# A change to a kernel

A Trainium2 kernel in raw Bass. Each change is traced through the code before it is run; then its result is given, and at the end why.

## The inputs

From the reference program:

~~~python
kernel_name = 'mk_adaln_d2_jaxref_r8_a68f01'
~~~

The reference program's inputs, by name, type and shape:

~~~text
L0_attn_embedded: float32 [1, 2048, 128]
L0_attn_Wq: float32 [128, 128]
L0_attn_bq: float32 [128]
L0_attn_Wk: float32 [128, 128]
L0_attn_bk: float32 [128]
L0_attn_Wv: float32 [128, 128]
L0_attn_bv: float32 [128]
L0_attn_gamma: float32 [128]
L0_attn_beta: float32 [128]
L0_ffn_ln1_w: float32 [128]
L0_ffn_ln2_w: float32 [128]
L0_ffn_wqkv: float32 [192, 128]
L0_ffn_wo: float32 [128, 128]
L0_ffn_gate_w: float32 [8, 128]
L0_ffn_w13: float32 [8, 512, 128]
L0_ffn_w2: float32 [8, 128, 256]
L0_c: float32 [1, 128]
L0_wmod: float32 [128, 768]
L1_attn_qw: float32 [128, 128]
L1_attn_kw: float32 [128, 128]
L1_attn_vw: float32 [128, 128]
L1_attn_ow: float32 [128, 128]
L1_ffn_wqkv: float32 [2, 128, 1536]
L1_ffn_q_scale: float32 [2, 64]
L1_ffn_k_scale: float32 [2, 64]
L1_ffn_wo: float32 [2, 512, 128]
L1_ffn_ln_g: float32 [2, 128]
L1_ffn_ln_b: float32 [2, 128]
L1_ffn_w1: float32 [2, 128, 682]
L1_ffn_b1: float32 [2, 682]
L1_ffn_w2: float32 [2, 341, 128]
L1_ffn_b2: float32 [2, 128]
L1_c: float32 [1, 128]
L1_wmod: float32 [128, 768]
~~~

## The kernel

This version passes the check below. Parts that the changes do not touch are left out, as marked.

~~~python
from contextlib import ExitStack
import concourse.bass as bass
from concourse import mybir
F32 = mybir.dt.float32
BF16 = mybir.dt.bfloat16
F32R = mybir.dt.float32r
I32 = mybir.dt.int32
ACT = mybir.ActivationFunctionType
ALU = mybir.AluOpType
AX = mybir.AxisListType
P = 128
S = 2048
NT = S // P
BANK = 512
NC = S // BANK
NH = 16
HD = P // NH
NPIECE = 3
HIGH = -4096
PROD = 4 * HD
# ... lines 21 to 27 stand in the diff
NPROBS = 3
VW = HD + 1
PART = S * NH // P
NE, FF = 8, 256
LH, LD = 8, 64
INNER = LH * LD
NPAIR = LH // 2
WINDOW = 64
KEYS = P + WINDOW
HID = int(P * 4 * 2 / 3)
LN_EPS = 1e-5
NEG = -1e30
def chunk(c):
    return slice(c * BANK, (c + 1) * BANK)
def bank(psum, n, wide=1):
    return psum[:, n * BANK:(n + wide) * BANK]
def load_inputs(nc, psum, x, x_T, ident, loads):
    with ExitStack() as ctx:
        x_tok = ctx.enter_context(nc.sbuf_tensor("x_tok", [P, NT, P], F32))
        turned = [bank(psum, c) for c in range(NC)]
        x_in = ctx.enter_context(nc.semaphore("x_in"))
        loaded = ctx.enter_context(nc.semaphore("loaded"))
        turned_full = ctx.enter_context(nc.semaphore("turned_full"))
        x_done = ctx.enter_context(nc.semaphore("x_done"))
        block = ctx.enter_context(nc.Block())
        here, there = loads[0::2], loads[1::2]
        @block.sync
        def _(sp):
            sp.dma_start(x_tok[:, :, :], x[0].rearrange("(t p) f -> p t f", p=P)).then_inc(x_in, 16)
            sp.dma_start(ident[0], ident[1]).then_inc(x_in, 16)
            for to, source in here:
                sp.dma_start(to, source).then_inc(loaded, 16)
            sp.wait_ge(loaded, 16 * len(loads))
        @block.scalar
        def _(act):
            for to, source in there:
                act.dma_start(to, source).then_inc(loaded, 16)
        @block.tensor
        def _(pe):
            pe.wait_ge(x_in, 32)
            for t in range(NT):
                m = nc.tensor.transpose(turned[t // 4][:, t % 4 * P:(t % 4 + 1) * P], x_tok[:, t, :], ident[0])
                if t % 4 == 3:
                    m.then_inc(turned_full, 1)
        @block.vector
        def _(dve):
            for c in range(NC):
                dve.wait_ge(turned_full, c + 1)
                nc.vector.tensor_copy(x_T[:, chunk(c)], turned[c][:, :]).then_inc(x_done, 1)
# ... lines 77 to 83 left out
        block = ctx.enter_context(nc.Block())
        @block.tensor
        def _(pe):
            for t in range(NT):
                m = nc.tensor.transpose(turned[t // 4][:, t % 4 * P:(t % 4 + 1) * P], x_T[:, t * P:(t + 1) * P], ident)
                if t % 4 == 3:
                    m.then_inc(turned_full, 1)
        @block.vector
        def _(dve):
            for c in range(NC):
                dve.wait_ge(turned_full, c + 1)
                nc.vector.tensor_copy(x_tok[:, 4 * c:4 * c + 4, :], turned[c][:, :].rearrange("p (t f) -> p t f", f=P)).then_inc(tok_done, 1)
        @block.sync
        def _(sp):
            for c in range(NC):
                sp.wait_ge(tok_done, c + 1)
                sp.dma_start(out[0, c * BANK:(c + 1) * BANK, :].rearrange("(t p) f -> p t f", p=P),
                             x_tok[:, 4 * c:4 * c + 4, :]).then_inc(stored, 16)
            sp.wait_ge(stored, 16 * NC)
# ... lines 103 to 112 left out
        block = ctx.enter_context(nc.Block())
        @block.scalar
        def _(act):
            for l, (c, _) in enumerate(layers):
                nc.scalar.activation(c_silu[:, l:l + 1], c, ACT.Silu).then_inc(silu_done, 1)
        @block.tensor
        def _(pe):
            for l, (_, wmod) in enumerate(layers):
                pe.wait_ge(silu_done, l + 1)
                for n in range(6):
                    m = nc.tensor.matmul(mod_ps[:, l, n // 3, n % 3:n % 3 + 1], wmod[:, n * P:(n + 1) * P],
                                         c_silu[:, l:l + 1], start=True, stop=True)
            m.then_inc(mod_full, 1)
# ... lines 126 to 139 left out
def norm(nc, psum, name, src_T, out_T, averages, eps, scale, shift=None, add_to=None):
    centred = shift is not None
    centring, mean_rows, first_rows = averages[:, 0:P], averages[:, P:P + 32], averages[:, 2 * P:3 * P]
    with ExitStack() as ctx:
        sb = lambda n, s: ctx.enter_context(nc.sbuf_tensor(f"{name}_{n}", s, F32))
# ... lines 145 to 149 left out
        sem = lambda n: ctx.enter_context(nc.semaphore(f"{name}_{n}"))
# ... lines 151 to 159 left out
        block = ctx.enter_context(nc.Block())
        @block.tensor
        def _(pe):
            if centred:
                for c in range(NC):
                    nc.tensor.matmul(less_mean[c], centring, src_T[:, chunk(c)], start=True, stop=True).then_inc(mean_off, 1)
            pe.wait_ge(square_done, NC)
            for c in range(NC):
                last = nc.tensor.matmul(var[32 * c:32 * c + 32, :], mean_rows, square[:, chunk(c)], start=True, stop=True)
            last.then_inc(var_full, 1)
            pe.wait_ge(inv_done, 1)
            for c in range(NC):
                rows = slice(32 * c, 32 * c + 32)
                nc.tensor.matmul(spread[c], first_rows[rows, :], inv[rows, :], start=True, stop=True).then_inc(spread_full, 1)
        @block.scalar
        def _(act):
            for c in range(NC):
                if centred:
                    act.wait_ge(mean_off, c + 1)
                nc.scalar.activation(square[:, chunk(c)], less_mean[c] if centred else src_T[:, chunk(c)], ACT.Square).then_inc(square_done, 1)
            act.wait_ge(eps_set, 1)
            act.wait_ge(var_full, 1)
            nc.scalar.activation(std[:, :], var, ACT.Sqrt, bias=eps_col[:, :]).then_inc(std_done, 1)
            if centred and add_to is None:
                for c in range(NC):
                    act.wait_ge(scaled_done, c + 1)
                    nc.scalar.activation(out_T[:, chunk(c)], scaled[:, chunk(c)], ACT.Identity, bias=shift)
# ... lines 187 to 204 left out
def project(nc, psum, name, h_T, wq, wk, wv, q_dram, k_dram, v_aug, bias=None, rope=None):
    NB = 3
    with ExitStack() as ctx:
        raw = [[bank(psum, 2 * b + n) for n in range(2)] for b in range(2)]
        v_ps = [bank(psum, 4 + b) for b in range(2)]
        sb = lambda n: ctx.enter_context(nc.sbuf_tensor(f"{name}_{n}", [P, NB, BANK], F32))
        full, turn = sb("full"), sb("turn")
        piece = ctx.enter_context(nc.sbuf_tensor(f"{name}_piece", [P, NB, 2, BANK], F32))
        sem = lambda n: ctx.enter_context(nc.semaphore(f"{name}_{n}"))
# ... lines 214 to 222 left out
        block = ctx.enter_context(nc.Block())
# ... lines 224 to 240 left out
        def _(dve):
# ... lines 242 to 247 left out
            for n, (c, i) in enumerate(work):
                to, ps = full[:, n % NB, :], raw[n % 2]
# ... lines 250 to 265 left out
            for c in range(NC):
                dve.wait_ge(v_full, c + 1)
                to = v_aug[:, 4 * c:4 * c + 4, :, 0:HD]
# ... lines 269 to 275 left out
        def _(pool):
            for n in range(len(work)):
                pool.wait_ge(high_done, n + 1)
                nc.gpsimd.tensor_tensor(piece[:, n % NB, 1, :], full[:, n % NB, :], piece[:, n % NB, 0, :], ALU.subtract).then_inc(low_done, 1)
        @block.sync
        def _(sp):
            for n, (c, i) in enumerate(work):
                sp.wait_ge(low_done, n + 1)
                to = k_dram[:, :, chunk(c)] if i else q_dram[:, c]
                sp.dma_start(to.rearrange("n p s -> p n s"),
                             piece[:, n % NB, :, :]).then_inc(stored[n % NB], 16)
            for b in range(NB):
                sp.wait_ge(stored[b], 16 * len(work[b::NB]))
def divide_by_sums(nc, psum, name, z_T, den, den_rows, x_T, ident, wo=None, gate=None):
    with ExitStack() as ctx:
# ... lines 291 to 294 left out
        sem = lambda n: ctx.enter_context(nc.semaphore(f"{name}_{n}"))
# ... lines 296 to 301 left out
        block = ctx.enter_context(nc.Block())
        @block.tensor
        def _(pe):
            pe.wait_ge(inv_done, 1)
            for part in range(S // PART):
                c, at = divmod(part * PART, BANK)
# ... lines 308 to 314 left out
            else:
                pe.wait_ge(z_done, NC)
# ... lines 317 to 321 left out
                pe.wait_ge(regroup_done, NC)
# ... lines 323 to 327 left out
        def _(dve):
# ... lines 329 to 337 left out
            for c in range(NC):
                dve.wait_ge(out_full, c + 1)
                if wo is not None:
                    nc.vector.scalar_tensor_tensor(x_T[:, chunk(c)], back[c], gate, x_T[:, chunk(c)], ALU.mult, ALU.add)
                else:
                    nc.vector.tensor_tensor(z_T[:, chunk(c)], x_T[:, chunk(c)], front[c], ALU.add)
class Plan:
# ... lines 345 to 353 stand in the diff
        tiles = [[(u, qt, pr, kc, i) for qt in range(4) for pr in range(2) for kc in range(c + 1 if causal else NC) for i in range(2)]
                 for u, (g, c) in enumerate(self.units)]
        self.stream = []
        self.turn_at = []
        self.done_at = []
        for u, mine in enumerate(tiles):
            for n, tile in enumerate(mine):
                if u > 0 and n == BEHIND:
                    self.turn_at.append(len(self.stream))
                    self.stream.append((u - 1,))
                self.stream.append(tile)
            self.done_at.append(len(self.stream))
# ... lines 366 to 371 stand in the diff
    def width(self, qt, c, kc):
        return (qt + 1) * P if self.causal and kc == c else BANK
    def from_column(self, u, kb):
        return max(0, kb - 4 * self.units[u][1]) * P if self.causal else 0
    def on_diagonal(self, u, kb):
        return kb // 4 == self.units[u][1]
def attention(nc, psum, name, causal, scale, q_dram, k_dram, v_aug, z_dram, z_T, den, x_T, ident, mask=None):
    plan = Plan(causal)
    units, steps, stream = plan.units, plan.steps, plan.stream
    NU, NS = len(units), len(steps)
# ... lines 382 to 388 stand in the diff
        neg_max = [sb(f"neg_max{b}", [P, 2, 8]) for b in range(2)]
# ... lines 390 to 410 stand in the diff
        neg_done = sem("neg_done")
        high_done = sem("high_done")
        low_done = sem("low_done")
        st_full = sem("st_full")
        st_free = sem("st_free")
# ... lines 416 to 419 left out
        QIN, KIN, MIN_, ZOUT = 16 * 4, 16 * 4, 16 * 2, 16 * 4
        diagonals = [s for s, (u, kb) in enumerate(steps) if plan.on_diagonal(u, kb)]
        diag_number = {s: n for n, s in enumerate(diagonals)}
        block = ctx.enter_context(nc.Block())
        @block.sync
        def _(sp):
            def set_ones(b):
                for i in range(2):
                    row = 64 * i + PROD
                    sp.dma_start(k_rows[b][row:row + 2, :, :].rearrange("n p s -> n (p s)"), ones[:, :]).then_inc(ones_in[b], 16)
            def zero_max(u):
# ... lines 431 to 442 stand in the diff
                    for a in range(2):
                        rows = slice(64 * i + 16 * a, 64 * i + 16 * a + 16)
                        piece = q_dram[a, c].rearrange("(g i d p) s -> g i d (p s)", g=NG, i=2, p=2)[g, i]
                        sp.dma_start(q_rows[u % NQ][rows, :, :].rearrange("r p s -> r (p s)"),
                                     piece.unsqueeze(0).to_broadcast([2, HD, 2 * BANK])).then_inc(q_in[u % NQ], 16)
            def put_max(u):
                sp.wait_ge(ring_free, plan.turn_at[u] + 1)
                for i in range(2):
                    row, at = 64 * i + PROD, i * 16
                    sp.dma_start(q_rows[u % NQ][row:row + 2, :, :].rearrange("o p (t q) -> o (p t) q", q=P),
                                 max_rows[u % 2][at:at + 16, :]).then_inc(m_in[u % NQ], 16)
# ... lines 454 to 457 left out
                    h = 4 * g + j
                    sp.dma_start(z_dram[h * (HD + 1):(h + 1) * (HD + 1), chunk(c)], z_sb[u % 2][32 * j:32 * j + HD + 1, :]).then_inc(z_out[u % 2], 16)
            load_k(0)
            sp.wait_ge(fill_set, 2)
            set_ones(0)
            load_q(2)
            zero_max(2)
            put_max(0)
            load_q(3)
            zero_max(3)
            for u, (g, c) in enumerate(units):
# ... lines 469 to 486 stand in the diff
            of_heads = z_dram.rearrange("(h r) s -> h r s", r=HD + 1)
            for n in range(4):
                some = slice(n * NH // 4, (n + 1) * NH // 4)
                sp.dma_start(z_T[n * P // 4:(n + 1) * P // 4, :], of_heads[some, 0:HD, :]).then_inc(z_in, 16)
# ... lines 491 to 493 left out
        def _(pool):
            for s, (u, kb) in enumerate(steps):
                if plan.on_diagonal(u, kb):
                    at = kb % 4 * P
                    for pr in range(2):
                        mine = probs[s % NPROBS][:, pr, :, at:at + P]
                        pool.wait_ge(st_free, 2 * s + pr + 1)
# ... lines 501 to 503 left out
                        else:
                            n = diag_number[s]
                            if n >= 2 and pr == 0:
                                pool.wait_ge(pv_done, diagonals[n - 2] + 1)
                            nc.gpsimd.affine_select(diag[n % 2][:, pr, :, :], mine, [[0, 2], [-1, P]], ALU.is_ge, 0.0, base=0,
                                                    channel_multiplier=1).then_inc(diag_done, 1)
        @block.vector
# ... lines 511 to 517 stand in the diff
                nc.vector.memset(one_only[:, HD:HD + 1], 1.0).then_inc(v_set, 1)
            def negate(u):
                dve.wait_ge(ring_free, plan.done_at[u])
                parts = units[u][1] + 1 if causal else NC
                nc.vector.tensor_reduce(neg_max[u % 2][:, :, :].rearrange("p i x -> p (i x)"), part_max[u % 2][:, :, 0:parts],
                                        AX.X, ALU.max, negate=True).then_inc(neg_done, 1)
# ... lines 524 to 530 left out
                                        ALU.subtract).then_inc(low_done, 1)
            for e, (u, *tile) in enumerate(stream):
                dve.wait_ge(ring_full, e + 1)
                if tile:
                    qt, pr, kc, i = tile
# ... lines 536 to 550 stand in the diff
                            negate(before)
                        if e == plan.done_at[before] + 1:
                            high(before)
                        if e == plan.done_at[before] + 2:
# ... lines 555 to 560 left out
        def _(act):
            for u in range(2):
                g, c = units[u]
                for i in range(2):
                    for a in range(2):
                        rows = slice(64 * i + 16 * a, 64 * i + 16 * a + 16)
# ... lines 567 to 571 left out
                for i in range(2):
                    row = 64 * i + PROD
                    act.dma_start(q_rows[u][row:row + 2, :, :].rearrange("n p s -> n (p s)"), zeros[:, :]).then_inc(zeros_in[u], 16)
            def take_z(u):
                act.wait_ge(pv_done, plan.first_step[u + 1])
                if u >= 2:
                    act.wait_ge(z_out[u % 2], ZOUT * (u // 2))
                nc.scalar.activation(z_sb[u % 2][:, :], z_ps[:, :], ACT.Copy).then_inc(z_free, 1)
            for s, (u, kb) in enumerate(steps):
                at = plan.from_column(u, kb)
                if s >= NPROBS:
# ... lines 583 to 629 stand in the diff
                u, kb = steps[s]
# ... lines 631 to 637 stand in the diff
                pe.wait_ge(st_free, 2 * s + 2)
                if plan.on_diagonal(u, kb):
                    pe.wait_ge(diag_done, 2 * diag_number[s] + 2)
                heads = [(j, 4 * units[u][0] + j, probs[s % NPROBS][:, j // 2, j % 2, :]) for j in range(4)]
                rows = lambda j: slice(32 * j, 32 * j + VW)
                middle = BANK if causal else min(BANK, max(0, kb - 4 * units[u][1]) * P)
                if middle < BANK:
                    for j, h, p in heads:
                        m = nc.tensor.matmul(z_ps[rows(j), middle:BANK], one_only[:, :], p[:, middle:BANK], start=first, stop=last,
                                             skip_group_check=True)
                if middle > at:
                    for j, h, p in heads:
                        m = nc.tensor.matmul(z_ps[rows(j), at:middle], v_aug[:, kb, h, :], p[:, at:middle], start=first, stop=last,
                                             skip_group_check=True)
                if not causal and plan.on_diagonal(u, kb):
                    n = diag_number[s] % 2
                    for j, h, p in heads:
# ... lines 655 to 679 stand in the diff
    with ExitStack() as ctx:
        sb = lambda n, d=F32: ctx.enter_context(nc.sbuf_tensor(f"route_{n}", [P, NT, NE], d))
        logits, is_top, order, taken, left = sb("logits"), sb("is_top"), sb("order"), [sb("first"), sb("second")], sb("left")
        share = sb("share")
        col = lambda n: ctx.enter_context(nc.sbuf_tensor(f"route_{n}", [P, NT], F32))
        top, best, gap, odds, total, w1, w2 = [col("top1"), col("top2")], col("best"), col("gap"), col("odds"), col("total"), col("w1"), col("w2")
# ... lines 686 to 688 left out
        logits_full = ctx.enter_context(nc.semaphore("logits_full"))
        rows_clear = ctx.enter_context(nc.semaphore("rows_clear"))
        step = ctx.enter_context(nc.semaphore("route_step"))
        gap_done = ctx.enter_context(nc.semaphore("gap_done"))
        odds_done = ctx.enter_context(nc.semaphore("odds_done"))
        pieces_done = ctx.enter_context(nc.semaphore("pieces_done"))
        rows_full = ctx.enter_context(nc.semaphore("rows_full"))
        wide = lambda a: a[:, :].unsqueeze(2).to_broadcast([P, NT, NE])
        block = ctx.enter_context(nc.Block())
        @block.tensor
        def _(pe):
            for t in range(NT):
                m = nc.tensor.matmul(logit_ps[:, t, :], h_T[:, t * P:(t + 1) * P], gate_w, start=True, stop=True)
            m.then_inc(logits_full, 1)
            pe.wait_ge(pieces_done, 1)
            for t in range(NT):
                m = nc.tensor.transpose(row_ps[t // 8][:, t % 8 * P:(t % 8 + 1) * P],
                                        pieces[:, t, :, :].rearrange("p n e -> p (n e)"), ident)
                if t % 8 == 7:
                    m.then_inc(rows_full, 1)
        @block.scalar
        def _(act):
            act.wait_ge(gap_done, 1)
            nc.scalar.activation(odds[:, :], gap[:, :], ACT.Exp).then_inc(odds_done, 1)
# ... lines 713 to 759 left out
def experts(nc, psum, h_T, w13, w2, w_rows, pick, y_T, x_T, gate):
    with ExitStack() as ctx:
        g_ps, u_ps, w_ps = ([bank(psum, 2 * n + b) for b in range(2)] for n in range(3))
        out_ps = bank(psum, 6)
        sb = lambda n, k: [ctx.enter_context(nc.sbuf_tensor(f"moe_{n}{b}", [P, BANK], F32)) for b in range(k)]
        silu, up, act_w = sb("silu", 2), sb("up", 2), sb("act_w", 4)
        total = sb("total", 1)[0]
        sem = lambda n: ctx.enter_context(nc.semaphore(f"moe_{n}"))
# ... lines 768 to 774 left out
        N = 2 * NE
        block = ctx.enter_context(nc.Block())
        @block.tensor
        def _(pe):
# ... lines 779 to 782 left out
            def body(c, some_before):
                at = bass.ds(c * BANK, BANK)
# ... lines 785 to 805 left out
        def _(act):
            def body(c):
                for n in range(N):
                    act.wait_ge(up_full, c * N + n + 1)
                    nc.scalar.activation(silu[n % 2][:, :], g_ps[n % 2][:, :], ACT.Silu).then_inc(silu_done, 1)
            with act.Fori(0, NC) as c:
                body(c)
# ... lines 813 to 835 left out
        block = ctx.enter_context(nc.Block())
        @block.vector
        def _(dve):
            nc.vector.tensor_copy(out_T[0:P // 2, :], src_T[0:P // 2, :])
        @block.scalar
        def _(act):
            nc.scalar.activation(out_T[P // 2:P, 1:S], src_T[P // 2:P, 0:S - 1], ACT.Copy)
        @block.gpsimd
        def _(pool):
            nc.gpsimd.memset(out_T[P // 2:P, 0:1], 0.0)
# ... lines 846 to 848 left out
def local_project(nc, psum, name, hs_T, w_in, w_v, tables, scales, pair_rows, pair_spread, q_T, k_T, v_tok, q_scale):
    with ExitStack() as ctx:
        sb = lambda n, s: ctx.enter_context(nc.sbuf_tensor(f"{name}_{n}", s, F32))
        sem = lambda n: ctx.enter_context(nc.semaphore(f"{name}_{n}"))
# ... lines 853 to 884 left out
        block = ctx.enter_context(nc.Block())
        items = [(c, n) for c in range(NC) for n in range(N)]
        @block.sync
        def _(sp):
            for c in range(NC):
                for i, w in ((0, 2), (1, 0)):
                    if c > 0:
                        sp.wait_ge(straight_done, (c - 1) * N + (i + 1) * NPAIR)
                    sp.dma_start(table[i][:, :, :], tables[:, w:w + 2, chunk(c)]).then_inc(table_in[i], 16)
# ... lines 894 to 992 left out
        def _(pool):
            for g, (c, n) in enumerate(items):
                m = n % NPAIR
                pool.wait_ge(swapped_done, g + 1)
                pool.wait_ge(straight_done, g + 1)
                if n < NPAIR and c > 0:
                    pool.wait_ge(k_done, (c - 1) * NPAIR + m + 1)
                to = k_turned[:, m, :] if n < NPAIR else q_T[:, 4 * c:4 * c + 4, m, :]
                tiles = lambda a: a if n < NPAIR else a.rearrange("p (t i) -> p t i", t=4)
                nc.gpsimd.tensor_tensor(to, tiles(straight[g % 2][:, :]), tiles(swapped[g % 2][:, :]), ALU.add).then_inc(turned, 1)
            pool.wait_ge(pad_set, 1)
def local_attend(nc, psum, name, q_T, k_T, v_tok, q_scale, w_out, bands, ident, ident_bf, x_T):
    with ExitStack() as ctx:
        sb = lambda n, s, d=F32: ctx.enter_context(nc.sbuf_tensor(f"{name}_{n}", s, d))
        sem = lambda n: ctx.enter_context(nc.semaphore(f"{name}_{n}"))
# ... lines 1008 to 1011 left out
        scale = [sb(f"scale{b}", [P, LH]) for b in range(2)]
# ... lines 1013 to 1016 left out
        probs = [sb(f"probs{b}", [P, LH, KEYS]) for b in range(2)]
# ... lines 1018 to 1040 left out
        block = ctx.enter_context(nc.Block())
# ... lines 1042 to 1073 left out
        def _(pool):
            def step(i, b, now, flip, put):
                if now:
                    t = i + 1
                    for u in range(2):
                        pool.wait_ge(inv_done, t * 2 + u + 1)
                        pool.wait_ge(exp_done, t * 2 + u + 1)
                        mine = probs[1 - b][:, heads_of(u), :]
                        nc.gpsimd.tensor_tensor(mine, mine, inv[1 - b][:, heads_of(u)].unsqueeze(2).to_broadcast([P, 4, KEYS]),
                                                ALU.mult).then_inc(share_done, 1)
            steps(pool, step)
# ... lines 1085 to 1183 left out
        def _(dve):
            def maxima(t, b, u):
                if u == 0:
                    after(dve, exp_done, (t - 1) * 2)
                    nc.vector.tensor_copy(scale[b][:, :].unsqueeze(1), q_scale[:, bass.ds(t, 1), :]).then_inc(scale_in, 1)
                dve.wait_ge(score_full, t * 2 + u + 1)
                for half in range(2):
                    nc.vector.tensor_reduce(neg_max[b][:, 4 * u + half:4 * u + half + 3:2],
                                            score[2 * half + u][:, 0:2 * KEYS].rearrange("p (h k) -> p h k", h=2),
                                            AX.X, ALU.max, negate=True).then_inc(max_done, 1)
                dve.wait_ge(scale_in, t + 1)
                dve.wait_ge(max_done, t * 4 + 2 * u + 2)
                nc.vector.tensor_tensor(bias[b][:, heads_of(u)], neg_max[b][:, heads_of(u)], scale[b][:, heads_of(u)], ALU.mult).then_inc(bias_done, 1)
# ... lines 1197 to 1200 left out
            def step(i, b, now, flip, put):
# ... lines 1202 to 1211 left out
                if put:
                    dve.wait_ge(out_full, i)
                    at = bass.ds((i - 1) * P, P)
                    nc.vector.tensor_tensor(x_T[:, at], x_T[:, at], out_ps[:, 0:P], ALU.add).then_inc(out_done, 1)
            steps(dve, step)
def feed_forward(nc, psum, name, u_T, w1, b1, w2, b2, x_T):
    parts = [min(P, HID - n * P) for n in range(-(-HID // P))]
    NP = len(parts)
    with ExitStack() as ctx:
# ... lines 1221 to 1223 left out
        sem = lambda n: ctx.enter_context(nc.semaphore(f"{name}_{n}"))
# ... lines 1225 to 1230 left out
        block = ctx.enter_context(nc.Block())
# ... lines 1232 to 1251 left out
        def _(act):
            for i, (c, n) in enumerate(work):
                act.wait_ge(up_full, i + 1)
                r = slice(0, parts[n])
                nc.scalar.activation(gelu[i % 2][r, :], g_ps[i % 2][r, :], ACT.Gelu, bias=b1[r, 1, n:n + 1]).then_inc(gelu_done, 1)
        @block.vector
        def _(dve):
            def add(c):
                dve.wait_ge(down_done, (c + 1) * NP)
                nc.vector.scalar_tensor_tensor(x_T[:, chunk(c)], out_ps[c % 2][:, :], b2, x_T[:, chunk(c)], ALU.add, ALU.add).then_inc(out_done, 1)
# ... lines 1262 to 1270 left out
def clear_semaphores(nc, first):
    last = max(nc.released_uncleared_semaphores)
    with nc.Block() as block:
        @block.gpsimd
        def _(pool):
            pool.sem_clear(range(first, last + 1))
def forward(nc, a, out):
    with ExitStack() as ctx:
        sb = lambda n, s, d=F32: ctx.enter_context(nc.sbuf_tensor(n, s, d))
        x_T, h_T, u_T = (sb(n, [P, S])[:, :] for n in ("x_T", "h_T", "u_T"))
        psum = ctx.enter_context(nc.psum_tensor("psum", [P, 8 * BANK], F32))
        q_dram = nc.dram_tensor("q_pieces", [2, NC, P, BANK], F32, kind="Internal").ap()
        k_dram = nc.dram_tensor("k_pieces", [2, P, S], F32, kind="Internal").ap()
        z_dram = nc.dram_tensor("z_heads", [NH * (HD + 1), S], F32, kind="Internal").ap()
        def held(scope, *names):
            return {n: scope.enter_context(nc.sbuf_tensor(f"{n}_sb", list(a[n].shape), a[n].dtype)) for n in names}
        full = lambda t: t[tuple(slice(None) for _ in t.shape)]
        early = held(ctx, "averages", "masks", "cols")
# ... lines 1289 to 1303 stand in the diff
            @block.scalar
            def _(act):
                for n, b in late.items():
                    act.dma_start(full(b), a[n]).then_inc(late_in, 16)
        w0, w1, w2 = early["w_attn0"], early["w_attn1"], early["w_attn2"]
# ... lines 1309 to 1324 left out
        with ExitStack() as rope:
            angle = rope.enter_context(nc.sbuf_tensor("rope_sb", [P, 2, S], F32))
            rope_in = rope.enter_context(nc.semaphore("rope_in"))
            with nc.Block() as block:
                @block.sync
                def _(sp):
                    sp.dma_start(angle[:, :, :], a["rope"]).then_inc(rope_in, 16)
                    sp.wait_ge(rope_in, 16)
# ... lines 1333 to 1338 left out
        with nc.Block() as block:
            @block.sync
            def _(sp):
                sp.wait_ge(late_in, 16 * len(late))
        w_rows = moe.enter_context(nc.sbuf_tensor("w_rows", [P, S], BF16))[:, :]
        router(nc, psum, u_T, full(late["gate_w"]), full(late["rank"]), ident_bf, w_rows)
# ... lines 1345 to 1350 stand in the diff
        divide_by_sums(nc, psum, "com2", z_T, den, den_rows, x_T, ident, w2[:, 3, :], gate_of(1, 0))
# ... lines 1352 to 1367 stand in the diff
                normed = ffn.enter_context(nc.sbuf_tensor(f"ffn{l}_T", [P, S], F32))[:, :]
                norm(nc, psum, f"lnf{l}", u_T, normed, averages, LN_EPS, cols[f"lg{l}"], cols[f"lb{l}"])
                feed_forward(nc, psum, f"ff{l}", normed, late["w_up"][:, l, :], late["b_up"][:, l], late["w_down"][:, l], cols[f"b2{l}"], h_T)
        with ExitStack() as last:
            with nc.Block() as block:
                @block.vector
                def _(dve):
                    nc.vector.scalar_tensor_tensor(x_T, h_T, gate_of(1, 1), x_T, ALU.mult, ALU.add)
# ... lines 1376 to 1381 left out
def constants():
# ... lines 1383 to 1395 left out
    pick = np.zeros((P, NE, P), bf16)
# ... lines 1397 to 1404 left out
    bands = np.stack([np.where(seen & (j >= 0), 0.0, NEG), np.where(seen, 0.0, NEG)])
    bands = np.stack([np.roll(bands, P, axis=2), bands])
# ... lines 1407 to 1420 left out
    scale = (base[None, :].astype(np.float64) ** power[:, None]).astype(f32)
    scale = np.concatenate([scale, scale], axis=1).T
    tables = np.stack([cos * scale, sin * scale, cos / scale, sin / scale], axis=1).astype(f32)
    c["tables"] = np.ascontiguousarray(np.tile(tables, (2, 1, 1)))
    return c
def layout(np, i):
# ... lines 1427 to 1430 left out
    rows = row_order()
# ... lines 1432 to 1458 left out
    for l in range(2):
        for n, s in enumerate((i["L1_ffn_q_scale"][l], i["L1_ffn_k_scale"][l])):
            one[f"scale{l}{2 * n}"] = np.tile(s, 2)
            one[f"scale{l}{2 * n + 1}"] = np.tile(s.reshape(2, -1)[::-1].reshape(-1), 2)
# ... lines 1463 to 1478 left out
~~~

## The check

Each version is built for the chip and then run in the instruction-level simulator with its race detector on. The run must end, and the outputs must be finite and agree with the reference within bounds. A version can fail by a data race, a semaphore race, a deadlock, NaN or inf, wrong values, a read of memory that it has not written, or a refusal by the build. The simulator fills memory that was never written with NaN and refuses most reads of bytes that still belong to an earlier tile.

## Change 1, to the kernel above

~~~diff
--- before.py
+++ after.py
@@ -21,7 +21,8 @@
 ROWS = PROD + 2
 NG = 4
 NQ = 4
-NRING = 3
+NSLOT = 7
+NK = 3
 BEHIND = 6
 SPARE = 10
 WARM = 256
@@ -345,9 +346,15 @@
     def __init__(self, causal):
         self.causal = causal
         if causal:
-            self.units = [(g, c) for g in range(NG) for c in (range(NC) if g % 2 == 0 else reversed(range(NC)))]
+            self.units = [(g if c % 2 else NG - 1 - g, c) for c in reversed(range(NC)) for g in range(NG)]
         else:
             self.units = [(g, c) for g in range(NG) for c in range(NC)]
+        self.k_loads = []
+        self.k_load_of = []
+        for g, c in self.units:
+            if not self.k_loads or self.k_loads[-1] != g:
+                self.k_loads.append(g)
+            self.k_load_of.append(len(self.k_loads) - 1)
         self.blocks = [4 * (c + 1) if causal else NT for g, c in self.units]
         self.steps = [(u, kb) for u in range(len(self.units)) for kb in range(self.blocks[u])]
         self.first_step = [sum(self.blocks[:u]) for u in range(len(self.units) + 1)]
@@ -366,6 +373,21 @@
         self.turn_at.append(len(self.stream))
         self.stream.append((len(tiles) - 1,))
         self.begun_at = [next(e for e, item in enumerate(self.stream) if item[0] == u and len(item) > 1) for u in range(len(tiles))]
+        self.owners = []
+        self.slot_of = {}
+        done = self.take_maxima(0, self.issued_by(0, 0))
+        for n, (u, kb) in enumerate(self.steps):
+            for pr in range(2):
+                for i in range(2):
+                    self.take(("scores", n, pr, i))
+                done = self.take_maxima(done, self.issued_by(u, (kb + (pr + 1) / 2) / self.blocks[u]))
+    def take(self, owner):
+        self.slot_of[owner] = len(self.owners)
+        self.owners.append(owner)
+    def take_maxima(self, done, count):
+        for e in range(done, count):
+            self.take(("maxima", e))
+        return max(done, count)
     def issued_by(self, u, share):
         at = [min(len(self.stream), t + 1 + SPARE) for t in self.turn_at] + [len(self.stream)]
         return at[u] + round((at[u + 1] - at[u]) * share)
@@ -382,7 +404,7 @@
     with ExitStack() as ctx:
         sb = lambda n, s, d=F32: ctx.enter_context(nc.sbuf_tensor(f"{name}_{n}", s, d))
         sem = lambda n: ctx.enter_context(nc.semaphore(f"{name}_{n}"))
-        k_rows = [sb(f"k_rows{b}", [P, 2, S]) for b in range(2)]
+        k_rows = [sb(f"k_rows{b}", [P, 2, S]) for b in range(NK)]
         q_rows = [sb(f"q_rows{b}", [P, 2, BANK]) for b in range(NQ)]
         probs = [sb(f"probs{b}", [P, 2, 2, BANK]) for b in range(NPROBS)]
         part_max = [sb(f"part_max{b}", [P, 16, 4]) for b in range(2)]
@@ -390,21 +412,19 @@
         max_pieces = [sb(f"max_pieces{b}", [P, 2, 2, 8]) for b in range(2)]
         max_rows = [sb(f"max_rows{b}", [32, P]) for b in range(2)]
         z_sb = [sb(f"z_sb{b}", [P, BANK]) for b in range(2)]
-        masked = [sb(f"masked{b}", [P, BANK], BF16) for b in range(NRING)] if causal else None
+        masked = [sb(f"masked{b}", [P, BANK], BF16) for b in range(4)] if causal else None
         diag = None if causal else [sb(f"diag{b}", [P, 2, 2, P]) for b in range(2)]
         one_only = None if causal else sb("one_only", [P, VW])
         ones, zeros = sb("ones", [16, BANK]), sb("zeros", [16, P])
-        st = [bank(psum, 2 * pr, 2).rearrange("p (i q) -> p i q", i=2) for pr in range(2)]
-        ring = [bank(psum, 4 + b) for b in range(NRING)]
-        z_ps = bank(psum, 7)
-        k_in = [sem(f"k_in{b}") for b in range(2)]
+        slot = lambda owner: plan.slot_of[owner] % NSLOT
+        z_ps = bank(psum, NSLOT)
+        k_in = [sem(f"k_in{b}") for b in range(NK)]
         q_in = [sem(f"q_in{b}") for b in range(NQ)]
         m_in = [sem(f"m_in{b}") for b in range(NQ)]
         z_out = [sem(f"z_out{b}") for b in range(2)]
         fill_set = sem("fill_set")
-        ones_in = [sem(f"ones_in{b}") for b in range(2)]
+        ones_in = [sem(f"ones_in{b}") for b in range(NK)]
         zeros_in = [sem(f"zeros_in{b}") for b in range(NQ)]
-        z_clear = sem("z_clear")
         v_set = sem("v_set")
         ring_full = sem("ring_full")
         ring_free = sem("ring_free")
@@ -431,12 +451,13 @@
                 for i in range(2):
                     row = 64 * i + PROD
                     sp.dma_start(q_rows[u % NQ][row:row + 2, :, :].rearrange("n p s -> n (p s)"), zeros[:, :]).then_inc(zeros_in[u % NQ], 16)
-            def load_k(g):
+            def load_k(n):
+                g, b = plan.k_loads[n], n % NK
                 for i in range(2):
                     for a in range(2):
                         rows = slice(64 * i + 16 * a, 64 * i + 16 * a + 16)
-                        sp.dma_start(k_rows[g % 2][rows, :, :].rearrange("r p s -> r (p s)"),
-                                     k_dram.rearrange("n (g i d p) s -> g i n d (p s)", g=NG, i=2, p=2)[g, i]).then_inc(k_in[g % 2], 16)
+                        sp.dma_start(k_rows[b][rows, :, :].rearrange("r p s -> r (p s)"),
+                                     k_dram.rearrange("n (g i d p) s -> g i n d (p s)", g=NG, i=2, p=2)[g, i]).then_inc(k_in[b], 16)
             def load_q(u):
                 g, c = units[u]
                 for i in range(2):
@@ -469,18 +490,20 @@
                 if u + 1 < NU:
                     put_max(u + 1)
                 if u == 0:
-                    load_k(1)
-                    set_ones(1)
+                    for b in range(1, NK):
+                        load_k(b)
+                        set_ones(b)
                 if u > 0:
                     store_z(u - 1)
-                last_of_group = u + 1 == NU or units[u + 1][0] != g
-                if u + NQ < NU or (last_of_group and g + 2 < NG):
+                n = plan.k_load_of[u]
+                more_k = (u + 1 == NU or plan.k_load_of[u + 1] != n) and n + NK < len(plan.k_loads)
+                if u + NQ < NU or more_k:
                     sp.wait_ge(st_full, 2 * plan.first_step[u + 1])
                 if u + NQ < NU:
                     zero_max(u + NQ)
                     load_q(u + NQ)
-                if last_of_group and g + 2 < NG:
-                    load_k(g + 2)
+                if more_k:
+                    load_k(n + NK)
             store_z(NU - 1)
             for b in range(2):
                 sp.wait_ge(z_out[b], ZOUT * (NU // 2))
@@ -511,7 +534,6 @@
         def _(dve):
             nc.vector.memset(zeros[:, :], 0.0).then_inc(fill_set, 1)
             nc.vector.memset(ones[:, :], 1.0).then_inc(fill_set, 1)
-            nc.vector.memset(z_ps[:, :], 0.0).then_inc(z_clear, 1)
             nc.vector.memset(v_aug[:, :, :, HD:HD + 1], 1.0).then_inc(v_set, 1)
             if not causal:
                 nc.vector.memset(one_only[:, 0:HD], 0.0).then_inc(v_set, 1)
@@ -536,15 +558,18 @@
                     c = units[u][1]
                     w = plan.width(qt, c, kc)
                     column = part_max[u % 2][:, (2 * i + pr) * 4 + qt, kc:kc + 1]
+                    tile = bank(psum, slot(("maxima", e)))
                     if causal and kc == c:
-                        nc.vector.tensor_tensor_reduce(masked[e % NRING][:, 0:w], ring[e % NRING][:, 0:w], mask[:, BANK - w:BANK], 1.0, NEG,
+                        if e >= 4:
+                            dve.wait_ge(ring_free, e - 3)
+                        nc.vector.tensor_tensor_reduce(masked[e % 4][:, 0:w], tile[:, 0:w], mask[:, BANK - w:BANK], 1.0, NEG,
                                                        ALU.add, ALU.max, column).then_inc(ring_free, 1)
                     else:
-                        nc.vector.tensor_reduce(column, ring[e % NRING][:, 0:w], AX.X, ALU.max).then_inc(ring_free, 1)
+                        nc.vector.tensor_reduce(column, tile[:, 0:w], AX.X, ALU.max).then_inc(ring_free, 1)
                 else:
                     if u >= 2:
                         dve.wait_ge(m_in[(u - 2) % NQ], MIN_ * ((u - 2) // NQ + 1))
-                    nc.vector.tensor_copy(max_rows[u % 2][:, :], ring[e % NRING][0:32, 0:P]).then_inc(ring_free, 1)
+                    nc.vector.tensor_copy(max_rows[u % 2][:, :], bank(psum, slot(("maxima", e)))[0:32, 0:P]).then_inc(ring_free, 1)
                 for before in range(NU):
                     if before < NU - 1:
                         if e == plan.done_at[before]:
@@ -583,47 +608,61 @@
                     act.wait_ge(pv_done, s - NPROBS + 1)
                 for pr in range(2):
                     act.wait_ge(st_full, 2 * s + pr + 1)
-                    nc.scalar.activation(probs[s % NPROBS][:, pr, :, at:BANK], st[pr][:, :, at:BANK], ACT.Exp, scale=scale).then_inc(st_free, 1)
+                    mine, a, b = probs[s % NPROBS], slot(("scores", s, pr, 0)), slot(("scores", s, pr, 1))
+                    if b == a + 1:
+                        both = bank(psum, a, 2).rearrange("p (i q) -> p i q", i=2)
+                        nc.scalar.activation(mine[:, pr, :, at:BANK], both[:, :, at:BANK], ACT.Exp, scale=scale).then_inc(st_free, 1)
+                    else:
+                        nc.scalar.activation(mine[:, pr, 0, at:BANK], bank(psum, a)[:, at:BANK], ACT.Exp, scale=scale)
+                        nc.scalar.activation(mine[:, pr, 1, at:BANK], bank(psum, b)[:, at:BANK], ACT.Exp, scale=scale).then_inc(st_free, 1)
                     if pr == 0 and u > 0 and kb == 2:
                         take_z(u - 1)
             take_z(NU - 1)
         @block.tensor
         def _(pe):
             issued = [0]
+            def slot_is_free(n):
+                if n >= 0:
+                    kind, *which = plan.owners[n]
+                    if kind == "maxima":
+                        pe.wait_ge(ring_free, which[0] + 1)
+                    else:
+                        pe.wait_ge(st_free, 2 * which[0] + which[1] + 1)
             def maxima(count):
                 for e in range(issued[0], count):
                     u, *tile = stream[e]
+                    n = plan.slot_of[("maxima", e)]
+                    to = bank(psum, n % NSLOT)
                     if tile:
                         qt, pr, kc, i = tile
                         g, c = units[u]
+                        b = plan.k_load_of[u] % NK
                         if e == plan.begun_at[u]:
                             pe.wait_ge(q_in[u % NQ], QIN * (u // NQ + 1))
                             pe.wait_ge(zeros_in[u % NQ], 32 * (u // NQ + 1))
-                            if u == 0 or units[u - 1][0] != g:
-                                pe.wait_ge(k_in[g % 2], KIN * (g // 2 + 1))
-                                pe.wait_ge(ones_in[g % 2], 32)
-                        if e >= NRING:
-                            pe.wait_ge(ring_free, e - NRING + 1)
+                            pe.wait_ge(k_in[b], KIN * (plan.k_load_of[u] // NK + 1))
+                            pe.wait_ge(ones_in[b], 32)
+                        slot_is_free(n - NSLOT)
                         w = plan.width(qt, c, kc)
                         rows = slice(64 * i, 64 * i + ROWS)
-                        nc.tensor.matmul(ring[e % NRING][:, 0:w], q_rows[u % NQ][rows, pr, qt * P:(qt + 1) * P].bitcast(F32R),
-                                         k_rows[g % 2][rows, pr, kc * BANK:kc * BANK + w].bitcast(F32R), start=True, stop=True,
+                        nc.tensor.matmul(to[:, 0:w], q_rows[u % NQ][rows, pr, qt * P:(qt + 1) * P].bitcast(F32R),
+                                         k_rows[b][rows, pr, kc * BANK:kc * BANK + w].bitcast(F32R), start=True, stop=True,
                                          skip_group_check=True).then_inc(ring_full, 1)
                     else:
                         pe.wait_ge(low_done, u + 1)
-                        pe.wait_ge(ring_free, e - NRING + 1)
-                        nc.tensor.transpose(ring[e % NRING][0:32, 0:P], max_pieces[u % 2][:, :, :, :].rearrange("p i n x -> p (i n x)"),
+                        slot_is_free(n - NSLOT)
+                        nc.tensor.transpose(to[0:32, 0:P], max_pieces[u % 2][:, :, :, :].rearrange("p i n x -> p (i n x)"),
                                             ident).then_inc(ring_full, 1)
                 issued[0] = max(issued[0], count)
             def scores(s, pr):
                 u, kb = steps[s]
-                g, c = units[u]
+                b = plan.k_load_of[u] % NK
                 at = plan.from_column(u, kb)
-                if s > 0:
-                    pe.wait_ge(st_free, 2 * (s - 1) + pr + 1)
                 for i in range(2):
+                    n = plan.slot_of[("scores", s, pr, i)]
+                    slot_is_free(n - NSLOT)
                     rows = slice(64 * i, 64 * i + ROWS)
-                    m = nc.tensor.matmul(st[pr][:, i, at:BANK], k_rows[g % 2][rows, pr, kb * P:(kb + 1) * P].bitcast(F32R),
+                    m = nc.tensor.matmul(bank(psum, n % NSLOT)[:, at:BANK], k_rows[b][rows, pr, kb * P:(kb + 1) * P].bitcast(F32R),
                                          q_rows[u % NQ][rows, pr, at:BANK].bitcast(F32R), start=True, stop=True, skip_group_check=True)
                 m.then_inc(st_full, 1)
             def products(s):
@@ -631,7 +670,6 @@
                 at = plan.from_column(u, kb)
                 first, last = kb == 0, kb == plan.blocks[u] - 1
                 if s == 0:
-                    pe.wait_ge(z_clear, 1)
                     pe.wait_ge(v_set, 1 if causal else 3)
                 if first and u > 0:
                     pe.wait_ge(z_free, u)
@@ -655,25 +693,29 @@
                         m = nc.tensor.matmul(z_ps[32 * j:32 * j + HD, middle:middle + P], v_aug[:, kb, h, 0:HD], diag[n][:, j // 2, j % 2, :],
                                              start=False, stop=last, skip_group_check=True)
                 m.then_inc(pv_done, 1)
-            def warm():
-                nc.tensor.matmul(st[1][:, 0, 0:WARM], ident, x_T[:, 0:WARM], start=True, stop=True, skip_group_check=True)
-            first = plan.issued_by(0, 0)
-            for count in range(2, first + 1, 2):
+            def keep_busy(n):
+                at = n % 2 * WARM
+                nc.tensor.matmul(z_ps[:, at:at + WARM], ident, x_T[:, 0:WARM], start=True, stop=True, skip_group_check=True)
+            opening = plan.issued_by(0, 0)
+            for count in range(2, opening + 1, 2):
                 maxima(count)
-                if count > first - 14:
-                    warm()
-            maxima(first)
-            for n in range(10):
-                warm()
+                if count > opening - 10:
+                    keep_busy(count // 2)
+            maxima(opening)
+            for n in range(3):
+                keep_busy(n)
             for s, (u, kb) in enumerate(steps):
                 if kb == 0:
                     pe.wait_ge(m_in[u % NQ], MIN_ * (u // NQ + 1))
                 scores(s, 0)
+                maxima(plan.issued_by(u, (kb + 0.5) / plan.blocks[u]))
                 scores(s, 1)
-                maxima(plan.issued_by(u, (kb + 0.5) / plan.blocks[u]))
+                maxima(plan.issued_by(u, (kb + 1) / plan.blocks[u]))
                 if s >= 2:
                     products(s - 2)
-                maxima(plan.issued_by(u, (kb + 1) / plan.blocks[u]))
+                else:
+                    for n in range(3):
+                        keep_busy(n)
             products(NS - 2)
             products(NS - 1)
 def router(nc, psum, h_T, gate_w, rank, ident, w_rows):
@@ -1289,15 +1331,22 @@
         mod = sb("mod", [P, 2, 2, 3])
         gated = sb("gated", [P, 2])
         ident = sb("ident_sb", [P, P])[:, :]
-        late = held(ctx, "w_in", "w_v", "w_out", "pair_rows", "pair_spread", "bands", "w_up", "b_up", "w_down")
+        weights = sb("weights", [P, 6 * 1024])
+        late = held(ctx, "pair_rows", "pair_spread", "bands", "w_up", "b_up", "w_down")
         attend = ctx.enter_context(ExitStack())
         z_T = u_T
         v_aug = attend.enter_context(nc.sbuf_tensor("v_aug", [P, NT, NH, VW], F32))
         den = attend.enter_context(nc.sbuf_tensor("den", [P, PART], F32))[:, :]
         early.update(held(attend, "den_rows", "mask_max", "wmods", "cs", "w_attn0", "bv0", "w_attn1", "w_attn2"))
         moe = ctx.enter_context(ExitStack())
-        late.update(held(moe, "gate_w", "rank", "pick", "w13", "w2"))
+        late.update(held(moe, "gate_w", "rank", "pick"))
+        late["w13"] = weights[:, 0:4096].rearrange("p (e f) -> p e f", e=NE)
+        late["w2"] = weights[:, 4096:6144].rearrange("p (e n h) -> p e n h", e=NE, n=2)
+        local = {"w_in": weights[:, 0:4096].rearrange("p (l a m o) -> p l a m o", l=2, a=4, m=NPAIR),
+                 "w_v": weights[:, 4096:5120].rearrange("p (l d) -> p l d", l=2),
+                 "w_out": weights[:, 5120:6144].rearrange("p (l m o) -> p l m o", l=2, m=NPAIR)}
         late_in = ctx.enter_context(nc.semaphore("late_in"))
+        local_in = ctx.enter_context(nc.semaphore("local_in"))
         first_sem = nc.free_semaphores[0]
         load_inputs(nc, psum, a["x"], x_T, (ident, a["ident"]), [(full(b), a[n]) for n, b in early.items()])
         with nc.Block() as block:
@@ -1345,6 +1394,11 @@
         experts(nc, psum, u_T, late["w13"], late["w2"], w_rows, late["pick"], h_T, x_T, gate_of(0, 1))
         moe.close()
         clear_semaphores(nc, first_sem)
+        with nc.Block() as block:
+            @block.scalar
+            def _(act):
+                for n, b in local.items():
+                    act.dma_start(full(b), a[n]).then_inc(local_in, 16)
         norm(nc, psum, "ln1a", x_T, h_T, averages, LN_EPS, scale_of(1, 0), shift_of(1, 0))
         project(nc, psum, "proj2", h_T, w2[:, 0, :], w2[:, 1, :], w2[:, 2, :], q_dram, k_dram, v_aug)
         attention(nc, psum, "att2", True, P ** -0.5, q_dram, k_dram, v_aug, z_dram, z_T, den, x_T, ident, mask_max)
@@ -1352,16 +1406,20 @@
         norm(nc, psum, "ln1b", x_T, h_T, averages, LN_EPS, scale_of(1, 1), shift_of(1, 1))
         attend.close()
         clear_semaphores(nc, first_sem)
+        with nc.Block() as block:
+            @block.sync
+            def _(sp):
+                sp.wait_ge(local_in, 16 * len(local))
         for l in range(2):
             shift_tokens(nc, f"shift{l}a", h_T, u_T)
-            with ExitStack() as local:
-                hold = lambda n, s: local.enter_context(nc.sbuf_tensor(f"local{l}_{n}", s, F32))
+            with ExitStack() as layer:
+                hold = lambda n, s: layer.enter_context(nc.sbuf_tensor(f"local{l}_{n}", s, F32))
                 q_local, k_local = hold("q_T", [P, NT, NPAIR, P]), hold("k_T", [P, NPAIR, WINDOW + S])
                 v_local, q_scale = hold("v_tok", [P, 1 + NT, INNER]), hold("q_scale", [P, NT, LH])
-                local_project(nc, psum, f"lproj{l}", u_T, late["w_in"][:, l], late["w_v"][:, l, :], a["tables"],
+                local_project(nc, psum, f"lproj{l}", u_T, local["w_in"][:, l], local["w_v"][:, l, :], a["tables"],
                               [cols[f"scale{l}{n}"] for n in range(4)], full(late["pair_rows"]), full(late["pair_spread"]),
                               q_local, k_local, v_local, q_scale)
-                local_attend(nc, psum, f"latt{l}", q_local, k_local, v_local, q_scale, late["w_out"][:, l],
+                local_attend(nc, psum, f"latt{l}", q_local, k_local, v_local, q_scale, local["w_out"][:, l],
                              [[late["bands"][:, half, i] for i in range(2)] for half in range(2)], ident, ident_bf, h_T)
             shift_tokens(nc, f"shift{l}b", h_T, u_T)
             with ExitStack() as ffn:
~~~

### Trace

1. The hunks, in order.
   - Constants: `NRING` goes, `NSLOT = 7` and `NK = 3` arrive.
   - `Plan.__init__`: causal units are reordered. `k_loads`, `k_load_of`, `owners`, `slot_of`, `take` and `take_maxima` are added.
   - Buffers: `k_rows` goes from 2 to 3, `masked` from 3 to 4. PSUM banks 0..6 become one rotating pool, `z_ps` stays bank 7, and `z_clear` is removed.
   - SP: `load_k` takes a load number, and the preload and reload conditions change.
   - DVE: the `z_ps` memset is removed, reads go through `slot(...)`, and a wait for `masked` is added.
   - ACT: Exp reads a pair of banks, or two single banks.
   - PE: `slot_is_free`, new K waits, `keep_busy` into bank 7, and a new issue order.
   - `forward`: a `weights` buffer is shared by `w13`/`w2` and later `w_in`/`w_v`/`w_out`, with semaphore `local_in`.

2. Slot numbering against issue order. The plan takes maxima up to `issued_by(0, 0)`. Then, for each step and `pr`, it takes two score slots and the maxima up to `(kb + (pr + 1) / 2) / blocks`, which is `kb + 0.5` and then `kb + 1`. PE runs `maxima(opening)`, `scores(s, 0)`, maxima to `kb + 0.5`, `scores(s, 1)`, maxima to `kb + 1`. The two sequences are identical, so owner n is the n-th PSUM user and bank n % 7 was last held by n - 7. The last count is `len(self.stream)`, so every item gets a slot.

3. Is a bank ever overwritten early? `slot_is_free(n - NSLOT)` waits `ring_free >= e + 1` for a maxima owner and `st_free >= 2s + pr + 1` for a score owner. When a pair lands on banks 6 and 0, `b == a + 1` is false and two Exps run, with only the second incrementing. The Trainium skill's PSUM page states that the ScalarE queue is strict FIFO, so the count covers the first Exp too. This closes.

4. Can the rotation deadlock in the non-causal call? A step holds 4 score slots and about 4 maxima: S0 S0 m m S1 S1 m m. The last m looks back seven places to the first S0 of the same step and so waits for Exp(s, 0). That Exp waits `pv_done >= s - NPROBS + 1` = s - 2, which products(s - 3) supplies, and PE issued those in step s - 1. The wait can be met.

5. `z_clear` is gone. ACT copies all of `z_ps[:, :]`, while products write only 17 rows of each 32. Are the other rows written? `keep_busy(n)` writes `z_ps[:, at:at + WARM]` with at = 0 or 256, on all 128 partitions. The three opening calls n = 0, 1, 2 cover both halves. The last `keep_busy` is at s = 1 and products(0) comes at s = 2 on the same queue, with matmuls completing in order. The values come from finite `x_T`. This closes.

6. `masked` rotates over four buffers, and `dve.wait_ge(ring_free, e - 3)` requires item e - 4 to be finished. Those are DVE's own earlier increments, so this closes.

7. The causal unit order, worked by hand:
   - c = 3 gives g = 0, 1, 2, 3.
   - c = 2 gives 3, 2, 1, 0.
   - c = 1 gives 0, 1, 2, 3.
   - c = 0 gives 3, 2, 1, 0.

   So `units[0] = (0, 3)` and `units[1] = (1, 3)`. `k_loads` is [0,1,2,3,2,1,0,1,2,3,2,1,0] and `k_load_of` begins 0, 1, 2, 3, 3, 4. Previously the first causal units were (0, 0), (0, 1), both on the same K group. Now unit 1 needs load 1.

8. Steady state of the K buffers. During the scores of u, maxima reach at most unit u + 2, since turn + 1 + 10 ends inside or exactly at the end of a 16-tile unit. Loads up to `k_load_of[u]` + 2 are therefore needed, and three buffers hold them. Load n + 3 is issued after `st_full` reaches the last step of load n. `k_in[b]` counts 64 per load, matching `KIN * (k_load_of[u] // NK + 1)`. The steady state closes; the opening needs its own check.

9. Opening of the causal call. Does load 1 arrive before it is needed? SP runs `load_k(0)`, `sp.wait_ge(fill_set, 2)`, `set_ones(0)`, `load_q(2)`, `zero_max(2)`, then `put_max(0)`. The latter begins `sp.wait_ge(ring_free, plan.turn_at[0] + 1)`.
   Unit 0 has c = 3, so 4·2·4·2 = 64 tiles at stream positions 0..63. Unit 1 places BEHIND = 6 tiles at 64..69, and the turn of unit 0 is item 70. SP therefore waits for `ring_free >= 71`.

10. PE at e = 64: `begun_at[1]` = 64, u = 1, b = 1 % 3 = 1. It executes `pe.wait_ge(k_in[b], KIN * (plan.k_load_of[u] // NK + 1))`, which is `k_in[1] >= 64`, then `ones_in[1] >= 32`. The increments come from `load_k(1)` and `set_ones(1)`. Both sit under `if u == 0:` in SP's unit loop, after `put_max(0)`, and also after `put_max(1)`.
    SP is held in `put_max(0)`, so neither DMA is issued. PE is held at 64, DVE can bring `ring_free` only to 64, and SP needs 71. The three wait in a ring.

11. Could something else supply `k_in[1]`? ACT's opening loop has five lines left out (567 to 571), inside its load of q rows for units 0 and 1. Load 1 already supplies the whole 64 from SP's four DMAs of 16, so the counts leave no place for an ACT K load in a passing design. The semaphores are created per call through `sem`, and here nothing is carried over from the first attention. No printed line breaks the ring.

12. Does the non-causal call suffer the same? Its units are (0, 0), (0, 1), and so on. Load 1 is first needed by unit 4, so the preload at u = 0 comes in time. Load 3 goes into buffer 0 after unit 3, because n + NK = 3 < 4. The first attention gets through.

13. Space and `forward`. `k_rows` grows by 16 KiB per partition and `masked` by 1 KiB. `weights` is 24 KiB and replaces separate `w_in`, `w_v` and `w_out` of the same total, while `w13` and `w2` no longer have their own space. No growth is apparent overall. The shared bytes are rewritten by ACT DMAs only after the block of `experts` has ended. `local_in` is created before `first_sem`, so the clears do not touch it, and it is waited to 48 before use. This closes.

14. Weighing. No build refusal or earlier fault appears: the first attention, the router and the experts trace cleanly. In the second, causal attention, SP waits for `ring_free >= 71` while PE waits for a K load that SP issues only afterwards. This follows from program order on every schedule. The forecast is a deadlock.

Verdict before the run: it deadlocks (chance of passing: 4 in 100).

### Result

The version deadlocked.

~~~text
DeadlockException: Deadlock detected!
simulate(): machine quiescent with 34 timeline(s) still parked — deadlock:
  core 0 I-11138: parked on SemWait { wait: SyncWait { sync_type: semaphore, id: 230, ant_name: Some("att1_ring_free"), wait_mode: sem_ge_imm, wait_value: Some(71), wait_reg: None }, receive_overhead_ns: 0 }
  core 0 I-11419: parked on SemWait { wait: SyncWait { sync_type: semaphore, id: 235, ant_name: Some("att1_st_free"), wait_mode: sem_ge_imm, wait_value: Some(25), wait_reg: None }, receive_overhead_ns: 35 }
  core 0 I-11824: parked on SemWait { wait: SyncWait { sync_type: semaphore, id: 229, ant_name: Some("att1_ring_full"), wait_mode: sem_ge_imm, wait_value: Some(65), wait_reg: None }, receive_overhead_ns: 7 }
[cut]
~~~

## Trying a fix

Steps 9 and 10 found it. SP is parked at `att1_ring_free` 71 in `put_max(0)` and DVE at `att1_ring_full` 65. `att1_st_free` 25 is Pool's first diagonal, s = 12, which confirms units[0] = (0, 3). `put_max(1)` needs load 2 alike, so both preloads must precede `put_max(0)`.

~~~diff
--- before.py
+++ after.py
@@ -482,4 +482,7 @@
             sp.wait_ge(fill_set, 2)
             set_ones(0)
+            for b in range(1, NK):
+                load_k(b)
+                set_ones(b)
             load_q(2)
             zero_max(2)
@@ -490,8 +493,4 @@
                 if u + 1 < NU:
                     put_max(u + 1)
-                if u == 0:
-                    for b in range(1, NK):
-                        load_k(b)
-                        set_ones(b)
                 if u > 0:
                     store_z(u - 1)
~~~

Loads 1 and 2 now depend only on `fill_set`, so PE can pass items 64 and 129 and supply the 71 and 136 that `put_max(0)` and `put_max(1)` await. Load 3 follows the scores of unit 0, before `put_max(2)` needs it. Each buffer still gets 64 for K and 32 for ones, and no space is added. The remaining risk is a fault in the causal rotation or the shared `weights`, which this run never reached. Chance of passing: 85 in 100.

The patched version passed the check.

The run confirms that the opening ring is gone and the causal rotation completes in the simulator (not run on a chip). The patch cures the fault and keeps the change; `load_q(2)` and all that follows it on SP up to `put_max(1)` are now issued after both preloads. "so both preloads must precede `put_max(0)`" is too strong: load 2 need only precede `put_max(1)`. "which confirms units[0] = (0, 3)" claims too much: the diagonal shows c = 3, not the group. "which this run never reached" is too wide for the causal rotation: the first 64 maxima items had already gone through the seven banks, but no scores had.

## Why change 1 failed

The rule comes from the code's queue order: a queue must issue a load before any wait of its own whose count needs results made with that load. Before the change, units 0 to 3 all used group 0, so preloading group 1 behind `put_max(0)` and `put_max(1)` was harmless. A chip would hang too, since its semaphore waits form the same cycle.

The trace in hindsight. The forecast was right, and by the right cause. Steps 9 and 10 decided it, and they hold.

Step 14 is false in "The first attention, the router and the experts trace cleanly. In the second, causal attention": the experts stand just before the `att2` block, but the message names `att1`, which is causal with c = 3 first. The call of `att1` is left out, so placing the failure in the printed causal call was a guess. Whether a non-causal call precedes it is not printed.

Step 5 is false in "17 rows of each 32": `HD = P // NH` is 8, so `VW` is 9 and `rows(j)` covers 9 rows of each 32. The finding there does not change, because `keep_busy` writes all 128 partitions.

Step 11 argued around left-out ACT lines by counting increments; the deadlock, and its end once the preloads moved, bear it out. The patched version ran the later code with the lines of the change kept, and it passed.

To carry over. When a reordering of work units makes consecutive units use different loaded buffers, check that the issuing queue starts each load before any wait of its own that needs results computed from it, for every preloaded buffer and not only the first.
